# A change to a kernel

A Trainium2 kernel in raw Bass. Each change is traced through the code before it is run; then its result is given, and at the end why.

## The inputs

The reference program's inputs, by name, type and shape:

~~~text
x: float32 [6250, 256]
src: int32 [106250]
dst: int32 [106250]
edge_attr_16: float32 [106250, 16]
edge_attr_4: float32 [106250, 4]
edge_attr_64: float32 [106250, 64]
L0_gnn_W_up0: float32 [64, 64]
L0_gnn_W_up1: float32 [64, 64]
L0_gnn_M1: float32 [16, 64]
L0_gnn_M2: float32 [64, 64]
L0_gnn_M3: float32 [64, 64]
L0_gnn_M4: float32 [64, 256]
L0_gnn_W_lin0: float32 [64, 64]
L0_gnn_W_lin1: float32 [64, 64]
L0_gnn_Wsc0: float32 [64, 64]
L0_gnn_Wsc1: float32 [64, 64]
L0_gnn_Wc0: float32 [64, 5]
L0_gnn_Wc1: float32 [64, 4]
L0_gnn_WB0: float32 [64, 64]
L0_gnn_WB1: float32 [64, 64]
L0_gnn_gamma0: float32 [64]
L0_gnn_beta0: float32 [64]
L0_gnn_gamma1: float32 [64]
L1_gnn_W_src: float32 [256, 256]
L1_gnn_gamma: float32 [256]
L1_gnn_beta: float32 [256]
L2_gnn_W: float32 [256, 256]
L2_gnn_W_e: float32 [64, 256]
L2_gnn_att_src: float32 [8, 32]
L2_gnn_att_dst: float32 [8, 32]
L2_gnn_att_edge: float32 [8, 32]
L2_gnn_bias: float32 [256]
L2_gnn_gamma: float32 [256]
L2_gnn_beta: float32 [256]
L3_gnn_W: float32 [256, 256]
L3_gnn_att_src: float32 [8, 32]
L3_gnn_att_dst: float32 [8, 32]
L3_gnn_bias: float32 [256]
L3_gnn_gamma: float32 [256]
L3_gnn_beta: float32 [256]
~~~

## The kernel

This version passes the check below. Parts that the changes do not touch are left out, as marked.

~~~python
from contextlib import ExitStack
import numpy as np
import concourse.bass as bass
from concourse import mybir
F32 = mybir.dt.float32
BF16 = mybir.dt.bfloat16
I32 = mybir.dt.int32
ALU = mybir.AluOpType
ACT = mybir.ActivationFunctionType
AX = mybir.AxisListType
DVE = mybir.EngineType.DVE
PE = mybir.EngineType.PE
ds = bass.ds
P = 128
N, E, D = 6250, 106250, 256
NT = 49
# ... lines 17 to 21 left out
ST = ET + NT
Z = 7
SP_ = Z * P
C = 64
H, CH = 8, 32
HW = CH + 1
TW = H * HW
G = 7
# ... lines 30 to 34 left out
U = 16
NB = ST // U
U2 = 10
NB2 = ST // U2
UC = 8
NBC = ST // UC
EU = 10
LW = 4 * P + 1
HD = 2 * H * (U + 1) + P + 1
class Count:
    def __init__(self, sem):
        self.sem, self.base, self.n = sem, 0, 0
    def inc(self, ins, by=1):
        ins.then_inc(self.sem, by)
        self.n += by
        return ins
    def value(self):
        return self.base + self.n
# ... lines 53 to 55 left out
    es = ExitStack()
# ... lines 57 to 106 left out
def reach(eng, sem, value):
    if not isinstance(value, int) or value > 0:
        eng.wait_ge(sem, value)
class Net:
    pass
def tiles(ap):
    return ap.rearrange("(t p) f -> p t f", p=P)
def wide(t):
    return t.rearrange("p a d -> p (a d)")
def prepare(nc, k):
    names = ["ld", "pd", "fill", "pool", "lf", "cnt", "c", "tile", "step", "gx", "gs", "f", "tr", "ev", "mt", "me", "ms",
             "ml", "nx", "pn", "sc", "sl", "st", "hd", "v", "ct", "cv", "e0", "e1", "w0", "w1", "d"]
    es, s = scope(nc, ["prep_" + n for n in names],
                  [("prep_" + n, k.gathered.pop()) for n in ("gd", "gr", "g0", "g1")])
    with es:
        S = {n: s["prep_" + n] for n in names + ["gd", "gr", "g0", "g1"]}
        def sb(name, shape, dt=F32):
            return es.enter_context(nc.sbuf_tensor("prep_" + name, shape, dt))
# ... lines 125 to 173 left out
        block = es.enter_context(nc.Block())
# ... lines 175 to 224 left out
        def _(g):
# ... lines 226 to 245 left out
            for m in range(Z):
                at = bass.IndirectOffsetOnAxis(ap=ti[:, m:m + 1], axis=0)
                g.indirect_dma_start(dsti[:, m, :], None, k.dst_tab, at).then_inc(S["gd"], 16)
            for m in range(Z):
                at = bass.IndirectOffsetOnAxis(ap=ti[:, m:m + 1], axis=0)
                g.indirect_dma_start(srci[:, m, :], None, k.src_tab, at).then_inc(S["gr"], 16)
            g.wait_ge(S["d"], 16 * 6)
            for m in range(Z):
                b = m % 2
                at = bass.IndirectOffsetOnAxis(ap=ti[:, m:m + 1], axis=0)
# ... lines 256 to 260 left out
        def _(a):
            for m in range(Z):
                b = m % 2
                a.wait_ge(S[f"g{b}"], 32 * (m // 2 + 1))
                a.dma_start(k.rbf_steps[m * P:(m + 1) * P, :], extra[b][:, :]).then_inc(S[f"e{b}"], 16)
                a.dma_start(k.sh_steps[m * P:(m + 1) * P, :], extrs[b][:, :]).then_inc(S[f"e{b}"], 16)
            a.wait_ge(S["e0"], 32 * 4)
            a.wait_ge(S["e1"], 32 * 3)
        @block.tensor
        def _(pe):
# ... lines 271 to 283 left out
            nc.tensor.transpose(ps[1][0:4 * Z, 0:P], meta[:, :, :].rearrange("p a m -> p (a m)"), k.ident[:, :]
                                ).then_inc(S["tr"], 1)
            pe.wait_ge(S["mt"], 2)
            nc.tensor.transpose(ps[6][0:2 * Z, 0:P], meta2[:, :, :].rearrange("p a m -> p (a m)"), k.ident[:, :]
                                ).then_inc(S["tr"], 1)
            pe.wait_ge(S["ct"], 2)
            nc.tensor.transpose(ps[7][0:1, 0:NB], ct[:, :], k.ident[0:NB, 0:NB]).then_inc(S["tr"], 1)
            nc.tensor.transpose(ps[7][:, 64:64 + NB], usew[:, :], k.ident[0:NB, 0:NB]).then_inc(S["tr"], 1)
        @block.vector
        def _(v):
            c = Count(S["v"])
            def step(ins):
                c.inc(ins)
                v.wait_ge(c.sem, c.value())
# ... lines 298 to 309 left out
            nc.vector.tensor_reduce(cnt[:, :], cmp[:, :, :], AX.X, ALU.add).then_inc(S["cnt"], 1)
# ... lines 311 to 349 left out
            v.wait_ge(S["tr"], 1)
            c.inc(nc.vector.tensor_copy(k.src_of[:, 0:4 * P], ps[2][:, 0:4 * P]))
            c.inc(nc.vector.tensor_copy(k.src_of[:, 4 * P:Z * P], ps[3][:, 0:3 * P]))
            v.wait_ge(S["tr"], 2)
            c.inc(nc.vector.tensor_copy(k.dst_in[:, 0:4 * P], ps[4][:, 0:4 * P]))
            c.inc(nc.vector.tensor_copy(k.dst_in[:, 4 * P:Z * P], ps[5][:, 0:3 * P]))
            v.wait_ge(S["tr"], 3)
# ... lines 357 to 375 left out
            v.wait_ge(S["tr"], 4)
            nc.vector.tensor_copy(metaT2[:, :], ps[6][0:2 * Z, 0:P]).then_inc(S["me"], 1)
            K = U + 1
# ... lines 379 to 393 left out
            v.wait_ge(S["tr"], 6)
# ... lines 395 to 399 left out
def row_stats(nc, k, tag):
    es, s = scope(nc, [tag + n for n in ("st", "ag", "ep", "sq", "rc")])
    with es:
# ... lines 403 to 405 left out
        block = es.enter_context(nc.Block())
        @block.vector
        def _(v):
# ... lines 409 to 415 left out
            v.wait_ge(s[tag + "sq"], 1)
# ... lines 417 to 422 left out
        def _(a):
            a.wait_ge(s[tag + "ep"], 1)
            nc.scalar.activation(std[:, :], k.rstd[:, :], ACT.Sqrt).then_inc(s[tag + "sq"], 1)
def project(nc, k, tag, load_weights, weight_loads, outputs, width, split=False, att=None, self_score=False):
    names = ["w", "h", "tr", "ht", "mm", "o", "sum", "fold", "st0", "st1", "kp", "sc"]
    es, s = scope(nc, [tag + n for n in names])
    with es:
        S = {n: s[tag + n] for n in names}
        def sb(name, shape, dt=F32):
            return es.enter_context(nc.sbuf_tensor(tag + name, shape, dt))
# ... lines 433 to 443 left out
        psT = es.enter_context(nc.psum_tensor(tag + "psT", [P, 2, 512], F32))
        psO = es.enter_context(nc.psum_tensor(tag + "psO", [P, 2, 512], F32))
        block = es.enter_context(nc.Block())
# ... lines 447 to 449 left out
            def _(g):
                g.memset(w[:, :, :], 0.0).then_inc(S["fold"], 1)
# ... lines 452 to 467 left out
        def _(a):
# ... lines 469 to 479 left out
            def evacuate(t, b):
# ... lines 481 to 484 left out
                if split:
# ... lines 486 to 488 left out
                    nc.scalar.activation(ov[:, 1], pv[:, 1], ACT.Copy).then_inc(S["o"], 1)
                else:
                    nc.scalar.activation(o[:, b, :], psO[:, b, 0:ow], ACT.Copy).then_inc(S["o"], 1)
# ... lines 492 to 497 left out
        def _(pe):
# ... lines 499 to 501 left out
            def turn(t, b):
                pe.wait_ge(S["h"], t + 1)
                reach(pe, S["ht"], t - 1)
                for q in range(2):
                    ins = nc.tensor.transpose(psT[:, b, q * P:(q + 1) * P], h[:, b, q * P:(q + 1) * P], k.ident[:, :])
                ins.then_inc(S["tr"], 1)
            def multiply(t, b):
                pe.wait_ge(S["ht"], t + 1)
                reach(pe, S["o"], t - 1)
                for q in range(2):
                    if split:
                        ins = nc.tensor.matmul(psO[:, b, q * D:(q + 1) * D], hT[:, b, q, :], w[:, q, :],
                                               start=True, stop=True)
                    else:
                        ins = nc.tensor.matmul(psO[:, b, 0:ow], hT[:, b, q, :], w[:, q, :],
                                               start=(q == 0), stop=(q == 1))
                ins.then_inc(S["mm"], 1)
# ... lines 519 to 524 left out
        def _(v):
            if att:
# ... lines 527 to 536 left out
                for q in range(2):
                    def total(out, a):
                        nc.vector.tensor_reduce(out, prod[:, q, a, :].rearrange("p (h c) -> p h c", c=CH),
                                                AX.X, ALU.add).then_inc(S["fold"], 1)
# ... lines 541 to 543 left out
            def copy(t, b):
                v.wait_ge(S["tr"], t + 1)
                reach(v, S["mm"], t - 1)
                nc.vector.tensor_copy(hT[:, b, :, :].rearrange("p q c -> p (q c)"),
                                      psT[:, b, 0:2 * P]).then_inc(S["ht"], 1)
# ... lines 549 to 556 left out
            if att:
                c = Count(S["sc"])
                def step(ins):
                    c.inc(ins)
                    v.wait_ge(c.sem, c.value())
# ... lines 562 to 572 left out
def aggregate(nc, k, tag, w_e, att_edge):
    names = ["idx0", "idx1", "idx2", "idx3", "sel", "off", "mm", "acc", "cl", "go", "deg", "w", "wz", "v", "lf0", "lf1", "lf2", "lf3", "ft", "fe", "em",
             "ev", "es0", "es1", "es2", "es3"]
    es, s = scope(nc, [tag + n for n in names], [(tag + n, k.gathered.pop()) for n in ("gat0", "gat1", "gat2", "gat3")])
    with es:
        S = {n: s[tag + n] for n in names + ["gat0", "gat1", "gat2", "gat3"]}
        def sb(name, shape, dt=F32):
            return es.enter_context(nc.sbuf_tensor(tag + name, shape, dt))
        W = D + 1
        idx = [sb(f"idx{b}", [P, U2], I32) for b in range(4)]
        rows = [sb(f"rows{b}", [P, U2, W]) for b in range(4)]
# ... lines 584 to 594 left out
        block = es.enter_context(nc.Block())
        f_sem, e_sem = [S[f"lf{b}"] for b in range(4)], [S[f"es{b}"] for b in range(4)]
        parts = ((0, 3), (3, EU // 2))
# ... lines 598 to 608 left out
        def _(sp):
# ... lines 610 to 612 left out
            def load(t, b, i, left):
                if later(i):
                    sp.wait_ge(r_sem[b], i * per)
                sp.dma_start(idx[b][:, :], k.src_of[:, ds(t * U2, U2)]).then_inc(i_sem[b], 16)
                if left and later(i):
                    sp.wait_ge(S["ft"], t - 3)
                if left == EU:
                    sp.dma_start(f[b][:, :, :], tiles(k.attr[ds(t * (EU * P), EU * P), :])).then_inc(f_sem[b], 16)
                elif left:
                    sp.dma_start(f[b][0:LE, 0, :], k.attr[FT * P:E, :]).then_inc(f_sem[b], 16)
            eras(sp, load)
        @block.gpsimd
        def _(g):
            def gather(t, b, i):
                g.wait_ge(i_sem[b], i * 16 + 16)
                if later(i):
                    g.wait_ge(S["mm"], (t - 3) * U2)
                g.sem_inc(S["go"], 1)
                for u in range(U2):
                    g.indirect_dma_start(rows[b][:, u, 0:D], None, k.table,
                                         bass.IndirectOffsetOnAxis(ap=idx[b][:, u:u + 1], axis=0)
                                         ).then_inc(r_sem[b], 16)
            fours(g, NB2, gather)
        @block.tensor
        def _(pe):
            def turn(t, b, i):
                pe.wait_ge(f_sem[b], i * 16 + 16)
                reach(pe, S["fe"], t)
                for n in range(EU // 2):
                    m = 0 if n < 3 else 1
                    ins = nc.tensor.transpose(psF[:, m, (n - 3 * m) * P:(n - 3 * m + 1) * P],
                                              f[b][:, 2 * n:2 * n + 2, :].rearrange("p u f -> p (u f)"), k.ident[:, :])
                ins.then_inc(S["ft"], 1)
# ... lines 646 to 652 left out
            def multiply(t, b, i, left):
                if left:
                    turn(t, b, i)
                pe.wait_ge(S["sel"], t + 1)
                pe.wait_ge(r_sem[b], i * per + per)
                for u in range(U2):
                    if later(i) or b * U2 + u >= 4:
                        pe.wait_ge(S["acc"], t * U2 + (u - 3))
                    nc.tensor.matmul(psA[:, (b * U2 + u) % 4, 0:W], sel[b % 2][:, u, :], rows[b][:, u, :], start=True,
                                     stop=True).then_inc(S["mm"], 1)
                if left:
                    attribute(t, b, i)
# ... lines 665 to 668 left out
        def _(a):
            def leave(t, b, i, left):
# ... lines 671 to 674 left out
                for m, (n0, n1) in enumerate(parts):
                    ins = nc.scalar.activation(fT[:, b, n0:n1, :].rearrange("p n e -> p (n e)"),
                                               psF[:, m, 0:(n1 - n0) * P], ACT.Copy)
# ... lines 678 to 681 left out
                for m, (n0, n1) in enumerate(parts):
                    ins = nc.scalar.activation(res[:, b, n0:n1, :].rearrange("p n e -> p (n e)"),
                                               psS[:, m, 0:(n1 - n0) * P], ACT.Copy)
                ins.then_inc(S["ev"], 1)
                a.wait_ge(S["ev"], t + 1)
                n = EU if left == EU else 2
                a.dma_start(k.edge_tab[ds(t * EU, n), :].rearrange("(n r) (h e) -> (r h) n e", r=2, h=H),
                            res[:, b, 0:n // 2, :]).then_inc(e_sem[b], 16)
            def one_hot(t, b, i):
                reach(a, S["mm"], (t - 1) * U2)
                for u in range(U2):
                    ins = nc.scalar.activation(sel[b % 2][:, u, :], k.iota[:, :], ACT.Abs, bias=k.dst_in[:, ds(t * U2 + u, 1)],
                                               scale=-1.0)
                ins.then_inc(S["off"], 1)
                a.wait_ge(S["off"], t + 1)
# ... lines 697 to 704 stand in the diff
        @block.vector
        def _(v):
            for b in range(4):
                nc.vector.memset(rows[b][:, :, D:], 1.0).then_inc(S["cl"], 1)
            nc.vector.memset(k.acc[:, :, :], 0.0).then_inc(S["cl"], 1)
            nc.vector.memset(V[:, :], 0.0).then_inc(S["wz"], 1)
            v.wait_ge(S["w"], 48)
            nc.vector.tensor_tensor(we[:, :], we[:, :], av[:, :], ALU.mult).then_inc(S["wz"], 1)
            v.wait_ge(S["wz"], 2)
            nc.vector.tensor_reduce(fold[:, :], we[:, :].rearrange("p (h c) -> p h c", c=CH), AX.X, ALU.add
# ... lines 715 to 719 left out
            def add(t, b, i):
                _, at = nc.values_load_multi_w_load_instructions(
                    k.node_tile[0:1, ds(t * U2, U2)], engines=[DVE], min_val=0, max_val=NT - 1,
                    skip_runtime_bounds_check_because="made in prepare() from counts of at most NT - 1")
                for u in range(U2):
                    v.wait_ge(S["mm"], t * U2 + (u + 1))
                    if u == 0 and isinstance(t, int) and t == 0:
                        v.wait_ge(S["cl"], 5)
                    else:
                        v.wait_ge(S["acc"], t * U2 + u)
                    to = wide(k.acc[:, ds(at[u], 1), :])
                    nc.vector.tensor_tensor(to, to, psA[:, (b * U2 + u) % 4, 0:W], ALU.add).then_inc(S["acc"], 1)
            pairs(v, NB2, add)
            v.wait_ge(S["acc"], ST)
            nc.vector.tensor_copy(k.deg[:, :], k.acc[:, :, D]).then_inc(S["deg"], 1)
            v.wait_ge(S["deg"], 1)
def convolve(nc, k, tag):
    names = ["idx0", "idx1", "lr0", "lr1", "ls0", "ls1", "w", "wf", "sel", "sk", "msg", "mm", "acc",
             "rt", "rx", "m1", "a1", "m2", "a2", "m3", "a3", "tp", "cl", "go"]
    es, s = scope(nc, [tag + n for n in names], [(tag + "gat0", k.gathered.pop()), (tag + "gat1", k.gathered.pop())])
    QB = UC // 2
    EC = QB * P
    with es:
        S = {n: s[tag + n] for n in names + ["gat0", "gat1"]}
        def sb(name, shape, dt=F32):
            return es.enter_context(nc.sbuf_tensor(tag + name, shape, dt))
        def pt(name, shape):
            return es.enter_context(nc.psum_tensor(tag + name, shape, F32))
# ... lines 748 to 750 left out
        rows = [sb(f"rows{b}", [P, UC, D]) for b in range(2)]
# ... lines 752 to 763 left out
        psT = pt("psT", [P, 2, 2, 512])
        psA = pt("psA", [P, 2, 2, D])
        block = es.enter_context(nc.Block())
# ... lines 767 to 782 left out
        def _(sp):
# ... lines 784 to 790 left out
            def load(t, b, i):
                if later(i):
                    sp.wait_ge(g_sem[b], i * (16 * UC))
                sp.dma_start(idx[b][:, :], k.src_of[:, ds(t * UC, UC)]).then_inc(i_sem[b], 16)
                if later(i):
                    sp.wait_ge(S["sk"], (t - 1) * QB)
                sp.dma_start(sh[b][:, :, :], k.sh_steps[ds(t * UC, UC), :].rearrange("t (e f) -> e t f", f=4)
                             ).then_inc(ls_sem[b], 16)
# ... lines 799 to 814 left out
        def _(a):
            def stage(q, t, b):
                n, free = (("rt", "m1"), ("m1", "m2"), ("m2", "m3"), ("m3", None))[q]
                a.wait_ge(S[n], t + 1)
                if free is not None:
                    reach(a, S[free], t - 1)
                else:
                    reach(a, S["tp"], (t - 1) * QB)
                to = (rT, r1, r2, r3)[q][b]
                nc.scalar.activation(to[:, :], psM[0:32, b, :] if q == 0 else psM[:, b, :],
                                     ACT.Copy if q == 0 else ACT.Silu).then_inc(S[("rx", "a1", "a2", "a3")[q]], 1)
# ... lines 826 to 862 left out
        def _(pe):
            pe.wait_ge(S["w"], 16 * 8)
            pe.wait_ge(S["wf"], 4)
            def turn(t, b, i):
                pe.wait_ge(lr_sem[b], i * 16 + 16)
                reach(pe, S["a3"], t - 1)
                for n in range(QB):
                    ins = nc.tensor.transpose(psM[0:32, b, n * P:(n + 1) * P],
                                              rbf[b][:, 2 * n:2 * n + 2, :].rearrange("p u f -> p (u f)"),
                                              k.ident[:, :])
                ins.then_inc(S["rt"], 1)
# ... lines 874 to 877 left out
            def last_layer(t, b, q):
# ... lines 879 to 881 left out
                for u in range(2):
                    half = slice(u * C, u * C + C)
# ... lines 884 to 886 left out
            def multiply(t, b, q):
# ... lines 888 to 900 left out
            turn(0, 0, 0)
            turn(1, 1, 0)
# ... lines 903 to 907 left out
            turn(2, 0, 1)
            last_layer(0, 0, 0)
            last_layer(0, 0, 1)
            def body(t, b, i):
                for q in range(QB):
                    if q == 1 and is_one(t + 1):
                        layer(3, t + 1, 1 - b)
                    if q == 1 and is_one(t + 2):
                        layer(1, t + 2, b)
                    if q == 3 and is_one(t + 2):
# ... lines 918 to 928 stand in the diff
            nc.vector.memset(k.acc[:, :, 0:D], 0.0).then_inc(S["cl"], 1)
            v.wait_ge(S["w"], 16 * 8)
            inv3 = float(1.0 / np.sqrt(np.float32(3.0)))
            nc.vector.tensor_scalar(m4[:, 3 * C:], m4[:, 3 * C:], inv3, None, ALU.mult).then_inc(S["wf"], 1)
            def select(t, b, i):
                reach(v, S["sk"], (t - 1) * QB)
                nc.vector.tensor_tensor(sel[b][:, :, :], k.iota[:, :].unsqueeze(1).broadcast_to([P, UC, P]),
                                        k.dst_in[:, ds(t * UC, UC)].unsqueeze(2).broadcast_to([P, UC, P]),
                                        ALU.is_equal).then_inc(S["sel"], 1)
            def products(t, b, i, q):
# ... lines 939 to 942 left out
                x = rows[b][:, 2 * q:2 * q + 2, :].rearrange("p u (k c) -> p u k c", c=C)
                tp = psT[:, q % 2, :, 0:D].rearrange("p u (k c) -> p u k c", c=C)
                nc.vector.tensor_tensor(prod[:, q % 2, :, 0:8:7, :], tp[:, :, 0:2, :],
                                        x[:, :, 0:1, :].broadcast_to([P, 2, 2, C]), ALU.mult)
                for u in range(2):
                    ins = nc.vector.tensor_tensor(
                        prod[:, q % 2, u, 1:7, :].rearrange("p (k x) c -> p k x c", k=2),
                        tp[:, u, 2:4, :].unsqueeze(2).broadcast_to([P, 2, 3, C]),
                        x[:, u, 1:4, :].unsqueeze(1).broadcast_to([P, 2, 3, C]), ALU.mult)
                ins.then_inc(S["msg"], 1)
            def tiles_of(at, n):
                return nc.values_load_multi_w_load_instructions(
                    k.node_tile[0:1, ds(at, n)], engines=[DVE], min_val=0, max_val=NT - 1,
                    skip_runtime_bounds_check_because="made in prepare() from counts of at most NT - 1")[1]
            def add(t, q, at):
                v.wait_ge(S["mm"], t * UC + (2 * q + 2))
                for u in range(2):
                    if isinstance(t, int) and t * UC + 2 * q + u == 0:
                        v.wait_ge(S["cl"], 1)
                    else:
                        v.wait_ge(S["acc"], t * UC + (2 * q + u))
                    to = wide(k.acc[:, ds(at[u], 1), 0:D])
                    nc.vector.tensor_tensor(to, to, psA[:, q % 2, u, :], ALU.add).then_inc(S["acc"], 1)
            select(0, 0, 0)
            products(0, 0, 0, 0)
            def body(t, b, i):
                first = isinstance(t, int) and t == 0
                at = [None, None, *tiles_of(0, UC - 2)] if first else tiles_of(t * UC - 2, UC)
                for q in range(QB):
                    if q == 2 and is_one(t + 1):
                        select(t + 1, 1 - b, i + b)
                    if q < QB - 1:
                        products(t, b, i, q + 1)
                    elif is_one(t + 1):
                        products(t + 1, 1 - b, i + b, 0)
                    if q:
                        add(t, q - 1, at[2 * q:2 * q + 2])
                    elif not first:
                        add(t - 1, QB - 1, at[0:2])
            batches(v, body)
# ... lines 983 to 1119 stand in the diff
    with es:
        S = {n: s[tag + n] for n in names}
        def sb(name, shape):
            return es.enter_context(nc.sbuf_tensor(tag + name, shape, F32))
        gamma = sb("gamma", [P, D])
        beta = sb("beta", [P, D])
        mean = sb("mean", [P, D])
        scale = sb("scale", [P, D])
        std = sb("std", [P, D])
        h = sb("h", [P, 2, G, D])
        sq = sb("sq", [P, 2, G, D])
        tt = sb("tt", [P, 2, G, D])
        rdeg = sb("rdeg", [P, NT])
        ps = es.enter_context(nc.psum_tensor(tag + "ps", [P, 2, 512], F32))
        block = es.enter_context(nc.Block())
        def group(t):
            return k.acc[:, t * G:(t + 1) * G, 0:D]
        def row(t):
            return k.acc[:, t, 0:D]
        def each(vector):
            return vector.unsqueeze(1).broadcast_to([P, G, vector.shape[1]])
        @block.sync
        def _(sp):
            for dst, parts in ((gamma, gammas), (beta, betas)):
                for off, a in parts:
                    sp.dma_start(dst[:, off:off + a.shape[0]], a.partition_broadcast(P)).then_inc(S["row"], 16)
        @block.scalar
        def _(a):
# ... lines 1148 to 1157 left out
            def square(t, b, i):
                a.wait_ge(S["d"], t + 1)
                reach(a, S["sum2"], t - 1)
                nc.scalar.activation(sq[:, b], group(t), ACT.Square).then_inc(S["sq"], 1)
# ... lines 1162 to 1166 left out
        def _(pe):
# ... lines 1168 to 1178 left out
            def total2(t, b, i, more):
                pe.wait_ge(S["sq"], t + 1)
# ... lines 1181 to 1189 left out
        def _(v):
# ... lines 1191 to 1219 left out
            if vectors:
                three = ps[:, 1, C:D].rearrange("p (x c) -> p c x", x=3)
                nc.vector.tensor_reduce(std[:, 0:C], three, AX.X, ALU.add).then_inc(S["r"], 1)
# ... lines 1223 to 1258 left out
def gat(nc, k, tag, edge, own):
# ... lines 1260 to 1262 left out
    es, s = scope(nc, [tag + n for n in names], [(tag + f"ga{b}", k.gathered.pop()) for b in range(3)])
    with es:
        S = {n: s[tag + n] for n in names + ["ga0", "ga1", "ga2"]}
        RW = TW + (H if own else 0)
        K = U + 1
        HU = H * U
        def sb(name, shape, dt=F32):
            return es.enter_context(nc.sbuf_tensor(tag + name, shape, dt))
        def pt(name, shape):
            return es.enter_context(nc.psum_tensor(tag + name, shape, F32))
        idx = [sb(f"idx{b}", [P, U], I32) for b in range(3)]
        rows = [sb(f"rows{b}", [P, U, RW]) for b in range(3)]
# ... lines 1275 to 1291 left out
        of = sb("of", [1, H, K])
        ob = sb("ob", [1, H, K])
        inc = sb("inc", [1, 2, HU])
# ... lines 1295 to 1301 left out
        psT = pt("psT", [HU, 512])
        psC = pt("psC", [P, 512])
        psA = pt("psA", [P, 4, 512])
        block = es.enter_context(nc.Block())
# ... lines 1306 to 1310 left out
        def _(sp):
            def load(t, b, i):
# ... lines 1313 to 1325 left out
                if later(i):
                    sp.wait_ge(S["A"], t - 2)
# ... lines 1328 to 1330 left out
        def _(g):
            def gather(t, b, i):
                g.wait_ge(ix[b], i * 16 + 16)
                for u in range(U):
                    if later(i) and u % 4 == 0:
                        g.wait_ge(S["mm"], t * U + (u + 4 - 3 * U))
                        g.sem_inc(S["go"], 1)
                    g.indirect_dma_start(rows[b][:, u, 0:TW], None, k.sender_rows,
                                         bass.IndirectOffsetOnAxis(ap=idx[b][:, u:u + 1], axis=0)
                                         ).then_inc(gas[b], 16)
            triples(g, NB, gather)
        @block.tensor
        def _(pe):
            def spread(t, b, i):
                _, at = nc.values_load_multi_w_load_instructions(
# ... lines 1346 to 1353 left out
            def sums(t, b, steps):
                for u in steps:
                    if u % (U // 2) == 0:
                        half = u // (U // 2)
                        pe.wait_ge(S["msg"], t * 2 + (half + 1))
                        pe.wait_ge(S["sel"], t * 2 + (half + 1))
# ... lines 1360 to 1362 left out
            def turn(t):
                pe.wait_ge(S["z"], t + 1)
                reach(pe, S["msg"], t * 2)
                nc.tensor.transpose(psT[:, 0:P], z[:, :, :].rearrange("p h u -> p (h u)"), k.ident[:, :]
                                    ).then_inc(S["zt"], 1)
            def edges_of(t):
# ... lines 1369 to 1371 left out
                nc.tensor.transpose(psC[0:1, HU:2 * HU], loc[:, 0:1], k.ident[:, :]).then_inc(S["tb"], 1)
            def columns(t, b, i):
                pe.wait_ge(S["cp"], t + 1)
# ... lines 1375 to 1378 left out
            def factors(t, b, i):
# ... lines 1380 to 1382 left out
                at = hd[b][0:1, 2 * H * K:2 * H * K + P]
                nc.tensor.matmul(psC[:, 3 * P:3 * P + H], at, al[0:1, :], start=True, stop=False)
                nc.tensor.matmul(psC[:, 3 * P:3 * P + H], at, minus[0:1, :], start=False, stop=True).then_inc(S["A"], 1)
            def back(t):
# ... lines 1387 to 1389 left out
                nc.tensor.transpose(psT[:, P:2 * P], df[:, :], k.ident[:, :]).then_inc(S["dt"], 1)
# ... lines 1391 to 1413 left out
        def _(a):
            def one_hot(t, half):
                u0 = half * (U // 2)
                reach(a, S["mm"], t * U + (u0 + U // 2 - U))
                for u in range(u0, u0 + U // 2):
                    ins = nc.scalar.activation(sel[:, u, :], k.iota[:, :], ACT.Abs, bias=k.dst_in[:, ds(t * U + u, 1)],
                                               scale=-1.0)
                ins.then_inc(S["c"], 1)
                a.wait_ge(S["c"], t * 2 + (half + 1))
                part = sel[:, u0:u0 + U // 2, :]
                nc.scalar.activation(part, part, ACT.Relu, bias=k.ones[:, 0:1], scale=-1.0).then_inc(S["sel"], 1)
            def body(t, b, i):
# ... lines 1426 to 1430 left out
                nc.scalar.activation(tb[0:1, :, 0:U], psC[0:1, HU:2 * HU].rearrange("o (h u) -> o h u", h=H), ACT.Copy
                                     ).then_inc(S["tr"], 1)
# ... lines 1433 to 1435 left out
                nc.scalar.activation(inc[0:1, 1, :].rearrange("o (h u) -> o h u", h=H), ob[0:1, :, 1:K], ACT.Copy
                                     ).then_inc(S["cp"], 1)
# ... lines 1438 to 1442 left out
                nc.scalar.activation(cin[:, :], psC[0:HU, 2 * HU:2 * HU + 2], ACT.Copy).then_inc(S["cs"], 1)
# ... lines 1444 to 1455 left out
        def _(v):
            for t_, c_ in ((tb, LOW), (of, LOW), (minus, -1.0), (tf, LOW), (ob, LOW)):
                nc.vector.memset(t_[:, :] if t_ is minus else t_[:, :, :], c_).then_inc(S["init"], 1)
            nc.vector.memset(k.acc[:, :, :], 0.0).then_inc(S["init"], 1)
# ... lines 1460 to 1476 left out
            def within(t, b, i):
# ... lines 1478 to 1485 left out
                else:
                    nc.vector.tensor_scalar(zz[:, :], psT[:, 0:P], useless, None, ALU.add).then_inc(S["v"], 1)
# ... lines 1488 to 1496 left out
            def between(t, b, i):
                nc.vector.tensor_copy(tf[0:1, :, 0], of[0:1, :, U]).then_inc(S["v"], 1)
                v.wait_ge(hds[b], i * 16 + 16)
                v.wait_ge(S["tr"], t + 1)
# ... lines 1501 to 1544 left out
                    nc.vector.tensor_tensor(to, to, psA[:, u % 4, 0:RW], ALU.add).then_inc(S["acc"], 1)
# ... lines 1546 to 1555 left out
            def body(t, b, i):
# ... lines 1557 to 1559 left out
                else:
                    at = tiles_of(t - 1)
# ... lines 1562 to 1583 left out
def attend(nc, k, tag, bias, gamma, beta, own, out=None):
    names = ["row", "ld0", "ld1", "h", "hb", "d", "ex", "t", "y", "sa", "ag", "ep", "sq", "sh", "n", "u", "x", "s0", "s1", "ag2", "gm"]
    es, s = scope(nc, [tag + n for n in names])
    with es:
        S = {n: s[tag + n] for n in names}
        def sb(name, shape):
            return es.enter_context(nc.sbuf_tensor(tag + name, shape, F32))
# ... lines 1591 to 1609 left out
        block = es.enter_context(nc.Block())
        sums = k.acc[:, :, 0:TW].rearrange("p n (h c) -> p n h c", c=HW)
# ... lines 1612 to 1675 left out
        def _(v):
# ... lines 1677 to 1679 left out
                def step(ins):
                    c.inc(ins)
                    v.wait_ge(c.sem, c.value())
# ... lines 1683 to 1724 left out
            def finish(t, b):
                v.wait_ge(S["n"], t + 1)
                nc.vector.tensor_tensor(y[:, b], y[:, b], each(gamma_row), ALU.mult).then_inc(S["gm"], 1)
                if own:
                    nc.vector.tensor_tensor(k.x[:, group(t), :], k.x[:, group(t), :], each(beta_row), ALU.add
                                            ).then_inc(S["u"], 1)
                v.wait_ge(S["gm"], t + 1)
                v.wait_ge(S["u"], t + 1)
                nc.vector.tensor_tensor(k.x[:, group(t), :], k.x[:, group(t), :], y[:, b], ALU.add).then_inc(S["x"], 1)
# ... lines 1734 to 1742 left out
    es, s = scope(nc, [tag + n for n in ("s0", "s1")], [(tag + f"g{b}", k.gathered.pop()) for b in range(2)])
    with es:
        row = [es.enter_context(nc.sbuf_tensor(f"{tag}row{b}", [P, H * P], F32)) for b in range(2)]
        block = es.enter_context(nc.Block())
        @block.gpsimd
        def _(g):
            for m in range(Z):
                b = m % 2
                reach(g, s[f"{tag}s{b}"], 16 * (m // 2))
                g.indirect_dma_start(row[b][:, :], None, k.edge_tab, bass.IndirectOffsetOnAxis(ap=k.tile_of[:, m:m + 1],
                                                                                               axis=0)
                                     ).then_inc(s[f"{tag}g{b}"], 16)
        @block.sync
        def _(sp):
            for m in range(Z):
                b = m % 2
                sp.wait_ge(s[f"{tag}g{b}"], 16 * (m // 2 + 1))
                sp.dma_start(k.edge_steps[m * P:(m + 1) * P, :], row[b][:, :]).then_inc(s[f"{tag}s{b}"], 16)
            sp.wait_ge(s[f"{tag}s0"], 16 * 4)
            sp.wait_ge(s[f"{tag}s1"], 16 * 3)
def build(nc, ins, out):
# ... lines 1764 to 1768 left out
    def dram(name, shape, dt=F32):
# ... lines 1770 to 1783 left out
    k.skip = dram("skip", [NP, D])
    k.sender_rows = dram("sender_rows", [NP, TW])
    with ExitStack() as es:
        def sb(name, shape, dt=F32):
            return es.enter_context(nc.sbuf_tensor(name, shape, dt))
# ... lines 1789 to 1796 left out
        k.ident = sb("ident", [P, P])
# ... lines 1798 to 1814 left out
        with nc.sbuf_tensor("acc0", [P, NT, D], F32) as k.acc:
# ... lines 1816 to 1823 left out
        def by_heads(name):
            def load(sp, w, sem):
                for q in range(2):
                    sp.dma_start(w[:, q, 0:TW].rearrange("p (h c) -> p h c", c=HW)[:, :, 0:CH],
                                 ins[name][q * P:(q + 1) * P, :].rearrange("p (h c) -> p h c", c=CH)).then_inc(sem, 16)
            return load
        project(nc, k, "p1", plain, 2, [(k.table, 0, D)], D)
        with nc.sbuf_tensor("acc1", [P, NT, D + 1], F32) as k.acc:
# ... lines 1832 to 1834 left out
        for layer in (2, 3):
# ... lines 1836 to 1840 left out
            with nc.sbuf_tensor(f"acc{layer}", [P, NT, TW + (H if last else 0)], F32) as k.acc:
# ... lines 1842 to 1855 left out
~~~

## The check

Each version is built for the chip and then run in the instruction-level simulator with its race detector on. The run must end, and the outputs must be finite and agree with the reference within bounds. A version can fail by a data race, a semaphore race, a deadlock, NaN or inf, wrong values, a read of memory that it has not written, or a refusal by the build. The simulator fills memory that was never written with NaN and refuses most reads of bytes that still belong to an earlier tile. The race detector takes semaphore waits and drains, with what follows from them, as order. Queue order serves between TensorE's matmuls and transposes, except in the row-tile case below; on another engine it does not order a compute instruction's write after an earlier compute instruction's read, whatever the distance. It also counts as data races, when nothing orders them, two engines on one PSUM bank and 32-partition quadrant, reads included; two matmuls from different row tiles of one tiling mode into one bank and quadrant; and two Pool instructions in which different Q7 cores both read or both write the same 16 partitions, the cores being counted from each operand's start partition. A wait on an engine's compute instruction covers its earlier compute instructions. Most reads of SBUF or PSUM bytes last written under another tensor's name are refused, padding included.

## Change 1, to the kernel above

~~~diff
--- before.py
+++ after.py
@@ -697,8 +697,10 @@
                 nc.scalar.activation(sel[b % 2][:, :, :], sel[b % 2][:, :, :], ACT.Relu, bias=k.ones[:, 0:1], scale=-1.0
                                      ).then_inc(S["sel"], 1)
             def body(t, b, i, left):
-                one_hot(t, b, i)
+                if not (isinstance(t, int) and t == NB2 - 1):
+                    one_hot(t + 1, (b + 1) % 4, i)
                 leave(t, b, i, left)
+            one_hot(0, 0, 0)
             eras(a, body)
             for b in range(4):
                 a.wait_ge(e_sem[b], 16 * 21)
@@ -918,11 +920,11 @@
                         layer(2, t + 2, b)
                     if q == 3 and is_one(t + 3):
                         turn(t + 3, 1 - b, i + (b + 3) // 2)
-                    multiply(t, b, q)
                     if q < QB - 2:
                         last_layer(t, b, q + 2)
                     elif is_one(t + 1):
                         last_layer(t + 1, 1 - b, q + 2 - QB)
+                    multiply(t, b, q)
             batches(pe, body)
         @block.vector
         def _(v):
@@ -983,137 +985,163 @@
             add(NBC - 1, QB - 1, tiles_of(ST - 2, 2))
             v.wait_ge(S["acc"], ST)
 def contract(nc, k, tag):
-    names = ["w", "wz", "cp", "skip0", "skip1", "tr", "at", "lin", "a", "sq", "v", "c", "b0", "b1", "out", "o"]
+    names = ["w", "skip0", "skip1", "tr", "at", "lin", "a", "sq", "c", "b", "out", "o"]
     es, s = scope(nc, [tag + n for n in names])
     with es:
         S = {n: s[tag + n] for n in names}
         def sb(name, shape):
             return es.enter_context(nc.sbuf_tensor(tag + name, shape, F32))
-        skip = [sb(f"skip{b}", [P, D]) for b in range(2)]
-        wl = sb("wl", [128, 4, C])
-        wb = sb("wb", [C, 2, C])
-        c0 = sb("c0", [C, 5])
-        c1 = sb("c1", [C, 4])
-        sums = sb("sums", [P, 2, D])
-        aT = sb("aT", [128, 2, 2, P])
-        A = sb("A", [C, 2, 4, P])
-        sq = sb("sq", [C, 2, 3, P])
-        vv = sb("vv", [C, 2, P])
-        q0 = sb("q0", [C, P])
-        q1 = sb("q1", [C, P])
-        B = sb("B", [C, 2, 4, P])
-        psT = es.enter_context(nc.psum_tensor(tag + "psT", [128, 2, 512], F32))
-        psL = es.enter_context(nc.psum_tensor(tag + "psL", [C, 2, 512], F32))
-        psO = es.enter_context(nc.psum_tensor(tag + "psO", [P, 2, 512], F32))
+        def pt(name, shape):
+            return es.enter_context(nc.psum_tensor(tag + name, shape, F32))
+        NQ = (NT + 7) // 8
+        skip = [sb(f"skip{b}", [P, 8, D]) for b in range(2)]
+        wl = sb("wl", [P, 2, C])
+        wb = sb("wb", [P, 2, C])
+        c0 = sb("c0", [P, 5])
+        c1 = sb("c1", [P, 4])
+        aT = [sb(f"aT{h}", [P, 2, 512]) for h in range(2)]
+        A = sb("A", [P, 2, 4, 512])
+        sq = sb("sq", [P, 2, 3, 512])
+        vv = sb("vv", [P, 512])
+        q0 = sb("q0", [P, 512])
+        q1 = sb("q1", [P, 512])
+        B = sb("B", [P, 2, 4, 512])
+        psT = pt("psT", [P, 2, 512])
+        psL = pt("psL", [P, 4, 512])
+        psO = pt("psO", [P, 2, 512])
         block = es.enter_context(nc.Block())
         skips = [S["skip0"], S["skip1"]]
-        @block.gpsimd
-        def _(g):
-            g.memset(wl[:, :, :], 0.0).then_inc(S["wz"], 1)
-            def stage(t, b, i):
-                reach(g, S["tr"], t - 1)
-                g.tensor_copy(sums[:, b, :], k.acc[:, t, 0:D]
-                              ).then_inc(S["cp"], 1)
-            for t in range(NT):
-                stage(t, t % 2, t // 2)
+        sides = (slice(0, C), slice(C, P))
+        def four(g, h):
+            return range(8 * g + 4 * h, min(8 * g + 4 * h + 4, NT))
+        def halves(g):
+            return [h for h in range(2) if four(g, h)]
+        def shape(g):
+            return slice(0, C * len(halves(g))), slice(0, P * len(four(g, 0)))
         @block.sync
         def _(sp):
-            sp.wait_ge(S["wz"], 1)
-            for n in range(4):
-                half = slice(n % 2 * C, n % 2 * C + C)
-                sp.dma_start(wl[half, n, :], k.w["W_lin1" if n else "W_lin0"]).then_inc(S["w"], 16)
-            for n in range(2):
-                sp.dma_start(wb[:, n, :], k.w[f"WB{n}"]).then_inc(S["w"], 16)
-            sp.dma_start(c0[:, :], k.w["Wc0"]).then_inc(S["w"], 16)
-            sp.dma_start(c1[:, :], k.w["Wc1"]).then_inc(S["w"], 16)
-            def load(t, b, i):
-                reach(sp, S["o"], t - 1)
-                sp.dma_start(skip[b][:, :], k.skip[t * P:(t + 1) * P, :]).then_inc(skips[b], 16)
-            for t in range(NT):
-                load(t, t % 2, t // 2)
+            for h in range(2):
+                for q in range(2):
+                    sp.dma_start(wl[sides[h], q, :], k.w["W_lin1" if h or q else "W_lin0"]).then_inc(S["w"], 16)
+                    sp.dma_start(wb[sides[h], q, :], k.w[f"WB{q}"]).then_inc(S["w"], 16)
+                sp.dma_start(c0[sides[h], :], k.w["Wc0"]).then_inc(S["w"], 16)
+                sp.dma_start(c1[sides[h], :], k.w["Wc1"]).then_inc(S["w"], 16)
+            for g in range(NQ):
+                reach(sp, S["o"], 2 * (g - 1))
+                n = min(8, NT - 8 * g)
+                sp.dma_start(skip[g % 2][:, 0:n, :], tiles(k.skip[8 * g * P:(8 * g + n) * P, :])
+                             ).then_inc(skips[g % 2], 16)
         @block.tensor
         def _(pe):
-            pe.wait_ge(S["w"], 16 * 8)
-            def maps(t, b, i):
-                reach(pe, S["at"], t - 1)
-                pe.wait_ge(S["cp"], t + 1)
-                for q in range(2):
-                    ins = nc.tensor.transpose(psT[:, b, q * P:(q + 1) * P], sums[:, b, q * 128:(q + 1) * 128],
-                                              k.ident[0:P, 0:P])
+            pe.wait_ge(S["w"], 16 * 12)
+            def turn(g, h):
+                reach(pe, S["at"], 2 * g + h)
+                for j, t in enumerate(four(g, h)):
+                    for q in range(2):
+                        ins = nc.tensor.transpose(psT[:, q, j * P:(j + 1) * P], k.acc[:, t, q * P:(q + 1) * P],
+                                                  k.ident[:, :])
                 ins.then_inc(S["tr"], 1)
-                pe.wait_ge(S["at"], t + 1)
-                reach(pe, S["sq"], t - 1)
+            def maps(g, h):
+                pe.wait_ge(S["at"], 2 * g + h + 1)
+                reach(pe, S["a"], g)
+                reach(pe, S["sq"], g)
+                cols = shape(g)[1]
                 for n in range(4):
-                    ins = nc.tensor.matmul(psL[:, b, n * P:(n + 1) * P], wl[:, n, :], aT[:, b, n // 2, :],
-                                           start=True, stop=True)
+                    ins = nc.tensor.matmul(psL[sides[h], n, cols], wl[sides[n % 2], n // 2, :],
+                                           aT[h][sides[n % 2], n // 2, cols], start=True, stop=True)
                 ins.then_inc(S["lin"], 1)
-            def out(t, b, i):
-                pe.wait_ge(S["b1"], t + 1)
-                reach(pe, S["o"], t - 1)
-                for n in range(4):
-                    ins = nc.tensor.matmul(psO[:, b, n * C:(n + 1) * C], B[:, b, n, :], wb[:, min(n, 1), :],
-                                           start=True, stop=True)
+            def out(g, jj):
+                pe.wait_ge(S["b"], g + 1)
+                reach(pe, S["o"], 2 * g + jj)
+                for j in (2 * jj, 2 * jj + 1):
+                    for n in range(4):
+                        for h in halves(g):
+                            if j < len(four(g, h)):
+                                ins = nc.tensor.matmul(psO[:, h, j % 2 * D + n * C:j % 2 * D + (n + 1) * C],
+                                                       B[sides[h], g % 2, n, j * P:(j + 1) * P],
+                                                       wb[sides[h], min(n, 1), :], start=True, stop=True)
                 ins.then_inc(S["out"], 1)
-            for t in range(NT + 1):
-                if t < NT:
-                    maps(t, t % 2, t // 2)
-                if t >= 1:
-                    out(t - 1, (t - 1) % 2, (t - 1) // 2)
+            for g in range(NQ + 1):
+                for h in range(2):
+                    if g < NQ and h in halves(g):
+                        turn(g, h)
+                    if g >= 1 and 2 * h < len(four(g - 1, 0)):
+                        out(g - 1, h)
+                if g < NQ:
+                    for h in halves(g):
+                        maps(g, h)
         @block.scalar
         def _(a):
-            def leave(t, b, i):
-                a.wait_ge(S["tr"], t + 1)
-                reach(a, S["lin"], t - 1)
-                nc.scalar.activation(aT[:, b, :, :].rearrange("p q c -> p (q c)"), psT[:, b, 0:2 * P],
-                                     ACT.Copy).then_inc(S["at"], 1)
-                a.wait_ge(S["lin"], t + 1)
-                reach(a, S["b1"], t - 1)
-                nc.scalar.activation(A[:, b, :, :].rearrange("p n e -> p (n e)"), psL[:, b, 0:4 * P],
-                                     ACT.Copy).then_inc(S["a"], 1)
-                nc.scalar.activation(sq[:, b, :, :].rearrange("p n e -> p (n e)"), psL[:, b, P:4 * P],
-                                     ACT.Square).then_inc(S["sq"], 1)
-            for t in range(NT):
-                leave(t, t % 2, t // 2)
+            def leave(g, h):
+                a.wait_ge(S["tr"], 2 * g + h + 1)
+                reach(a, S["lin"], 2 * (g - 1) + h + 1)
+                cols = shape(g)[1]
+                for q in range(2):
+                    ins = nc.scalar.activation(aT[h][:, q, cols], psT[:, q, cols], ACT.Copy)
+                ins.then_inc(S["at"], 1)
+            def mapped(g):
+                a.wait_ge(S["lin"], 2 * g + len(halves(g)))
+                reach(a, S["b"], g - 1)
+                rows, cols = shape(g)
+                for n in range(1, 4):
+                    ins = nc.scalar.activation(sq[rows, g % 2, n - 1, cols], psL[rows, n, cols], ACT.Square)
+                ins.then_inc(S["sq"], 1)
+                for n in range(4):
+                    ins = nc.scalar.activation(A[rows, g % 2, n, cols], psL[rows, n, cols], ACT.Copy)
+                ins.then_inc(S["a"], 1)
+            for g in range(NQ):
+                for h in halves(g):
+                    leave(g, h)
+                mapped(g)
         @block.vector
         def _(v):
-            v.wait_ge(S["w"], 16 * 8)
+            v.wait_ge(S["w"], 16 * 12)
             chain = Count(S["c"])
             def step(ins):
                 chain.inc(ins)
                 v.wait_ge(chain.sem, chain.value())
-            def polynomials(t, b, i):
-                a0, a1, w = A[:, b, 0, :], A[:, b, 1:4, :], vv[:, b, :]
-                v.wait_ge(S["sq"], t + 1)
-                v.wait_ge(S["a"], t + 1)
-                step(nc.vector.tensor_reduce(w, sq[:, b].rearrange("p x e -> p e x"), AX.X, ALU.add))
-                reach(v, S["out"], t - 1)
-                def mul_add(out, in_, m, plus):
-                    return nc.vector.tensor_scalar(out, in_, m, plus, ALU.mult, ALU.add)
-                def stt(out, in0, scalar, in1, op0, op1):
-                    return nc.vector.scalar_tensor_tensor(out=out, in0=in0, scalar=scalar, in1=in1, op0=op0, op1=op1)
-                chain.inc(mul_add(q0[:, :], a0, c0[:, 3:4], c0[:, 1:2]))
-                step(mul_add(q1[:, :], a0, c1[:, 2:3], c1[:, 1:2]))
-                chain.inc(nc.vector.tensor_tensor(q0[:, :], q0[:, :], a0, ALU.mult))
-                step(nc.vector.tensor_tensor(q1[:, :], q1[:, :], a0, ALU.mult))
-                chain.inc(stt(q0[:, :], w, c0[:, 4:5], q0[:, :], ALU.mult, ALU.add))
-                step(stt(q1[:, :], w, c1[:, 3:4], q1[:, :], ALU.mult, ALU.add))
-                step(stt(q0[:, :], q0[:, :], c0[:, 0:1], a0, ALU.add, ALU.mult))
-                chain.inc(stt(B[:, b, 0, :], w, c0[:, 2:3], q0[:, :], ALU.mult, ALU.add))
-                stt(B[:, b, 1:4, :], q1[:, :].unsqueeze(1).broadcast_to([C, 3, P]), c1[:, 0:1], a1,
-                    ALU.add, ALU.mult).then_inc(S["b1"], 1)
-                v.wait_ge(S["b1"], t + 1)
-                v.wait_ge(chain.sem, chain.value())
-            def finish(t, b, i):
-                v.wait_ge(S["out"], t + 1)
-                v.wait_ge(skips[b], i * 16 + 16)
-                nc.vector.tensor_tensor(k.acc[:, t, 0:D], psO[:, b, 0:D],
-                                        skip[b][:, :], ALU.add).then_inc(S["o"], 1)
-            for t in range(NT + 1):
-                if t < NT:
-                    polynomials(t, t % 2, t // 2)
-                if t >= 1:
-                    finish(t - 1, (t - 1) % 2, (t - 1) // 2)
-            v.wait_ge(S["o"], NT)
+            def stt(out, in0, scalar, in1, op0, op1):
+                return nc.vector.scalar_tensor_tensor(out=out, in0=in0, scalar=scalar, in1=in1, op0=op0, op1=op1)
+            def polynomials(g):
+                rows, cols = shape(g)
+                b = g % 2
+                a0, w, p0, p1 = A[rows, b, 0, cols], vv[rows, cols], q0[rows, cols], q1[rows, cols]
+                def of(c, n):
+                    return c[rows, n:n + 1]
+                v.wait_ge(S["sq"], g + 1)
+                step(nc.vector.tensor_tensor(w, sq[rows, b, 0, cols], sq[rows, b, 1, cols], ALU.add))
+                chain.inc(nc.vector.tensor_tensor(w, w, sq[rows, b, 2, cols], ALU.add))
+                v.wait_ge(S["a"], g + 1)
+                reach(v, S["out"], 2 * (g - 1))
+                chain.inc(nc.vector.tensor_scalar(p0, a0, of(c0, 3), of(c0, 1), ALU.mult, ALU.add))
+                step(nc.vector.tensor_scalar(p1, a0, of(c1, 2), of(c1, 1), ALU.mult, ALU.add))
+                chain.inc(nc.vector.tensor_tensor(p0, p0, a0, ALU.mult))
+                step(nc.vector.tensor_tensor(p1, p1, a0, ALU.mult))
+                chain.inc(stt(p0, w, of(c0, 4), p0, ALU.mult, ALU.add))
+                step(stt(p1, w, of(c1, 3), p1, ALU.mult, ALU.add))
+                chain.inc(stt(p0, p0, of(c0, 0), a0, ALU.add, ALU.mult))
+                step(stt(B[rows, b, 1:4, cols], p1.unsqueeze(1).broadcast_to([p1.shape[0], 3, p1.shape[1]]), of(c1, 0),
+                         A[rows, b, 1:4, cols], ALU.add, ALU.mult))
+                stt(B[rows, b, 0, cols], w, of(c0, 2), p0, ALU.mult, ALU.add).then_inc(S["b"], 1)
+                v.wait_ge(S["b"], g + 1)
+            def finish(g, jj):
+                v.wait_ge(S["out"], 2 * g + jj + 1)
+                v.wait_ge(skips[g % 2], 16 * (g // 2 + 1))
+                for h in halves(g):
+                    n = min(2, len(four(g, h)) - 2 * jj)
+                    j = 4 * h + 2 * jj
+                    ins = nc.vector.tensor_tensor(k.acc[:, 8 * g + j:8 * g + j + n, 0:D],
+                                                  psO[:, h, 0:n * D].rearrange("p (t d) -> p t d", d=D),
+                                                  skip[g % 2][:, j:j + n, :], ALU.add)
+                ins.then_inc(S["o"], 1)
+            for g in range(NQ + 1):
+                if g < NQ:
+                    polynomials(g)
+                if g >= 1:
+                    for jj in range(2):
+                        if 2 * jj < len(four(g - 1, 0)):
+                            finish(g - 1, jj)
+            v.wait_ge(S["o"], 2 * (NQ - 1) + 1)
 def batch_norm(nc, k, tag, gammas, betas, vectors):
     names = ["row", "deg", "h", "y", "sum", "m", "d", "sq", "sum2", "r", "sd", "t", "u", "x"]
     es, s = scope(nc, [tag + n for n in names])
~~~

### Trace

1. The hunks in order.
   - Aggregate, ScalarE: `one_hot(t + 1, (b + 1) % 4, i)` now precedes `leave(t, ...)`, with `one_hot(0, 0, 0)` ahead of the loop. It touches `sel[b % 2]` and the semaphores `off`, `sel` and `mm`.
   - Convolve, TensorE: `multiply(t, b, q)` moves behind `last_layer(..., q + 2)`. It touches `psT`, `psA`, `msg` and `tp`.
   - Contract is rewritten for groups of 8 tiles. Both GpSimd jobs go, and `k.acc` is transposed directly. `psT` has 2 banks, `psL` 4 and `psO` 2. The semaphores are `w`, `skip0/1`, `tr`, `at`, `lin`, `a`, `sq`, `c`, `b`, `out` and `o`.

2. Aggregate buffers. Does the early one-hot overwrite a `sel` still in use? `one_hot(t+1)` waits for `mm` >= t*10, so the matmuls of batches 0..t-1 are done, and `sel[(t+1)%2]` was last read by batch t-1. For t=0 no wait is needed, since batch 1 takes the untouched `sel[1]`. At t=40 the wait is 400, which covers batch 39.

3. Aggregate progress. `multiply(t-1)` needs `sel` >= t, from `one_hot(t-1)`, issued two bodies before `one_hot(t+1)`. Its `turn(t-1)` needs `fe` >= t-1, which `leave(t-2)` should supply, also earlier on ScalarE. Neither needs `one_hot(t+1)`, so this part has no cycle in the printed lines. `eras` is left out, so it is not visible whether the last t is a Python int. If it is not, the extra read is at columns 880..889, and `dst_in` is filled up to Z*P = 896.

4. Convolve. `last_layer(t, b, q+2)` writes `psT[:, q % 2]`, which `products(t, q)` reads. Formerly it followed `multiply(t, b, q)`, which consumes those products. Does `last_layer` hold its own wait on `msg`? Lines 879-881, ahead of its matmul loop, are left out, so the printed lines cannot settle this. For progress, `products(q)` needs `last_layer(q)` and, for `prod`, `multiply(q-2)`, both issued at TensorE trip q-2 or before. Waiting for those products before `multiply(q)` closes no loop.

5. Contract constants. NQ = (49+7)//8 = 7. Groups 0..5 have both halves with 4 tiles each. Group 6 has `four(6,0)` = {48} and `four(6,1)` empty, so its shape is partitions 0:64, columns 0:128. The weight loads number 2*(4+2) = 12, which agrees with `16 * 12`. The rows of `wl` get W_lin0 only for side 0, q 0, which is n=0. The other three slots get W_lin1, as before.

6. Contract memory. PSUM is 2+4+2 = 8 banks, exactly 16 KiB. New SBUF is skip 16384, wl and wb 1024, c0 and c1 36, aT 8192, A 16384, sq 12288, vv, q0 and q1 6144, B 16384: 76836 bytes. `acc0` adds 50176. The other residents are partly left out, so a total cannot be formed; nothing printed shows an excess.

7. Row tiles. In `maps`, n even reads partitions 0:64 and n odd 64:128, while n selects the `psL` bank, so each bank sees one row tile. In `out`, row tile h writes bank h of `psO`. No two row tiles share a bank and quadrant. Operand start partitions are 0 or 64 throughout.

8. Reuse of contract buffers.
   - `psT`: `turn(g,h)` waits for `at` >= 2g+h, all earlier copies.
   - `aT[h]`: `leave` waits for `lin` >= 2(g-1)+h+1, through `maps(g-1,h)`.
   - `psL`: `maps` waits for `a` and `sq` >= g.
   - `A` and `sq`: `mapped` waits for `b` >= g-1.
   - `B`: `polynomials(g)` waits for `out` >= 2(g-1), past the outputs of group g-2.
   - `psO`: `out(g,jj)` waits for `o` >= 2g+jj, past every earlier finish.
   
   These protect the data. The `psO` wait is strong, because banks 0 and 1 are filled by each `out` with two tiles of 256 columns.

9. First trip. TensorE at g=0 issues `turn(0,0)`, `turn(0,1)`, `maps(0,0)`, `maps(0,1)`. ScalarE copies both halves in between and runs `mapped(0)` at `lin` = 2, giving `sq` = 1 and `a` = 1. VectorE runs `polynomials(0)`, giving `b` = 1. At g=0 VectorE has no finish, because of `if g >= 1`.

10. Second trip on TensorE, g=1:
    - h=0: `turn(1,0)` needs `at` >= 2, met. `out(0,0)` needs `b` >= 1 and no `o`; it fills `psO` and sets `out` = 1.
    - h=1: `turn(1,1)` needs `at` >= 3, which `leave(1,0)` gives (`tr` = 3, `lin` >= 1). Then `out(0,1)` executes `reach(pe, S["o"], 2 * g + jj)` with g=0, jj=1, so it waits for `o` >= 1.
    - Only afterwards come `maps(1,0)` and `maps(1,1)`.

11. Who raises `o` to 1? Only `finish` increments it, and the first is `finish(0,0)`. VectorE at g=1 issues `polynomials(1)` before that. Its first line is `v.wait_ge(S["sq"], g + 1)`, hence `sq` >= 2. The second `sq` increment is in `mapped(1)`, behind `a.wait_ge(S["lin"], 2 * g + len(halves(g)))`, hence `lin` >= 4. `lin` stands at 2, and only `maps(1,0)` and `maps(1,1)` add to it. TensorE cannot reach them while `out(0,1)` waits.

12. Could another line break the loop? Each engine takes its own waits in stream order. The old loop had one `out` per tile and a two-tile lag (`reach(pe, S["o"], t - 1)`), while the new second `out` needs the finish of the first within the same trip. The skip load for group 0 is `reach(sp, S["o"], -2)`, so it waits for nothing and cannot help. The cycle is TensorE on `o`, VectorE on `sq`, ScalarE on `lin`, back to TensorE, with fixed integer values, so it occurs on every schedule.

13. Weighing. The convolve reordering may hide a race in unseen lines, but nothing printed shows it. The space total is unformed. The contract cycle is certain once that block starts: `o` stays 0, `sq` 1, `lin` 2. The forecast is that the version stops in `contract` at group 1 with the three engines waiting on each other.

Verdict before the run: it deadlocks (chance of passing: 2 in 100).

### Result

The version deadlocked.

~~~text
DeadlockException: Deadlock detected!
simulate(): machine quiescent with 58 timeline(s) still parked — deadlock:
  core 0 I-3980: parked on SemWait { wait: SyncWait { sync_type: semaphore, id: 202, ant_name: Some("t0o"), wait_mode: sem_ge_imm, wait_value: Some(2), wait_reg: None }, receive_overhead_ns: 0 }
  core 0 I-4056: parked on SemWait { wait: SyncWait { sync_type: semaphore, id: 202, ant_name: Some("t0o"), wait_mode: sem_ge_imm, wait_value: Some(1), wait_reg: None }, receive_overhead_ns: 29 }
  core 0 I-4435: parked on SemWait { wait: SyncWait { sync_type: semaphore, id: 196, ant_name: Some("t0lin"), wait_mode: sem_ge_imm, wait_value: Some(4), wait_reg: None }, receive_overhead_ns: 8 }
[cut]
~~~

## Trying a fix

Steps 10 and 11 found it: `t0o` >= 1 is `out(0, 1)` on TensorE, and `t0lin` >= 4 is `mapped(1)`. `t0o` >= 2 is the skip load of group 2, a bystander; VectorE's `sq` wait is in the cut part. `maps(g, h)` must precede `out(g - 1, 1)`.

~~~diff
--- before.py
+++ after.py
@@ -1066,9 +1066,11 @@
                     if g < NQ and h in halves(g):
                         turn(g, h)
-                    if g >= 1 and 2 * h < len(four(g - 1, 0)):
-                        out(g - 1, h)
+                    if g >= 1 and h == 0:
+                        out(g - 1, 0)
                 if g < NQ:
                     for h in halves(g):
                         maps(g, h)
+                if g >= 1 and 2 < len(four(g - 1, 0)):
+                    out(g - 1, 1)
         @block.scalar
         def _(a):
~~~

`maps(g, h)` now raises `lin` before `out(g - 1, 1)` waits, so `mapped(g)`, `polynomials(g)` and `finish(g - 1, 0)` can run. The order of `out` calls and the final `o` of 13 stay. `polynomials(g)` needs only outputs through group g-2, already issued. The remaining risks are the reordered `last_layer`, whose `msg` wait is likely in left-out lines, and the early one-hot in `aggregate`; both look sound, so a pass is likely. Chance of passing: 85 in 100.

The patched version passed the check.

The run confirms that moving `out(g - 1, 1)` behind `maps(g, h)` ends the deadlock; the patched version was not run on a chip. The patch cures the fault and gives up only that output's place before the maps. The "must precede" is too strong: issuing `finish(g - 1, 0)` ahead of `polynomials(g)` would also break the cycle, by the code. The `msg` wait stays a guess at left-out lines.

## Why change 1 failed

The deciding rule comes from the code: each engine meets its waits in stream order. Before the change TensorE issued `maps(t, ...)` ahead of `out(t - 1, ...)`, and with two `psO` buffers that output waited for a finish which VectorE issued two trips earlier. A chip would hang too, since the Trainium skill's "Debugging Trainium Hangs" lists unsatisfiable semaphore waits among kernel-level hang causes.

The trace in hindsight. The forecast was right. Steps 10 and 11 decided it, by following the second output's wait through VectorE and ScalarE back to TensorE, and both hold. The 76836 bytes, the 12 weight loads and the stalled values `o` 0, `sq` 1, `lin` 2 all recount correctly. Step 4 rested on left-out lines for the `psT` guard, step 3 on the unseen `eras`, and step 6 on an unformed space total. The patched version keeps the aggregate and convolve reorderings and the same contract buffers, so in the simulator all three doubts close; which unseen line orders `last_layer` after `products` stays unprinted.

To carry over. When a software-pipelined loop is regrouped so that one trip issues several output steps sharing a buffer, follow each output's buffer wait through the other engines' streams. Check that no increment it depends on comes from work queued behind it on the same engine.
